# Four-layer graph neural network forward pass over a batch of graphs

A Trainium2 kernel in Tile, and a series of changes to it. Each change is traced through the code, then its result is given.

Each graph's 512 nodes stand as four blocks of 128 partitions, and `network(b)` is a generator that carries one graph through `layer0`, `layer1`, `layer2` and `layer3`. The closing loop starts one graph per round and advances the live generators in turn, so several graphs sit in different layers; in the first two rounds `prepare()` also builds masks, score vectors and the layer 2 adjacency. TensorE does transposes and matmuls into eight PSUM banks, ScalarE does exponentials, tanh and copies, VectorE does reductions and fused elementwise work, and GpSimd takes powers and broadcast adds. Constants live in `cst`, the N × N working matrices in `big`, node features in `wk` and small statistics in `sm`; the framework derives every semaphore from the tile accesses and hands a slot on once its previous tile has been read.

## The inputs

The reference program's inputs, by name, type and shape:

~~~text
x: float32 [32, 512, 128]
adj: float32 [512, 512]
L0_gnn_a: float32 [256, 1]
L1_gnn_Wp: float32 [128, 128]
L1_gnn_bp: float32 [128]
L1_gnn_a_src: float32 [128]
L1_gnn_a_dst: float32 [128]
L1_gnn_gat_g: float32 [128]
L1_gnn_gat_b: float32 [128]
L1_gnn_eps: float32 [1]
L1_gnn_W1: float32 [128, 128]
L1_gnn_b1: float32 [128]
L1_gnn_mlp_g: float32 [128]
L1_gnn_mlp_b: float32 [128]
L1_gnn_W2: float32 [128, 128]
L1_gnn_b2: float32 [128]
L2_gnn_W: float32 [2, 128, 128]
L2_gnn_e: float32 [1, 256]
L2_gnn_bias: float32 [128]
L3_gnn_W: float32 [128, 128]
L3_gnn_a_src: float32 [128, 1]
L3_gnn_a_dst: float32 [128, 1]
~~~

## The kernel

This version passes the check below.

~~~python
from contextlib import ExitStack
import concourse.bass as bass
import concourse.tile as tile
from concourse import mybir
from concourse.masks import make_identity
from concourse._compat import with_exitstack
F32 = mybir.dt.float32
AF = mybir.ActivationFunctionType
ALU = mybir.AluOpType
P = 128
LEAKY = 0.2
LN_EPS = 1e-5
L0_EPS = 1e-14
FILL = -3.0e38
LOWEST = -3.4e38
L2_NEG = 9.0e15
STAGE = "stage"
@with_exitstack
def tile_gnn_stack(
    ctx: ExitStack,
    tc: tile.TileContext,
    x,
    adj,
    l0_a,
    l1_wp,
    l1_bp,
    l1_a_src,
    l1_a_dst,
    l1_gat_g,
    l1_gat_b,
    l1_eps,
    l1_w1,
    l1_b1,
    l1_mlp_g,
    l1_mlp_b,
    l1_w2,
    l1_b2,
    l2_w,
    l2_e,
    l2_bias,
    l3_w,
    l3_a_src,
    l3_a_dst,
    out,
):
    nc = tc.nc
    B, N, D = x.shape
    NB = N // P
    ME = l2_e.shape[1]
    NK = ME // P
    PSUM = bass.MemoryType.PSUM
    cst = ctx.enter_context(tc.tile_pool(name="cst", bufs=1))
    big = ctx.enter_context(tc.tile_pool(name="big", bufs=1))
    wk = ctx.enter_context(tc.tile_pool(name="wk", bufs=2))
    sm = ctx.enter_context(tc.tile_pool(name="sm", bufs=3))
    ps = ctx.enter_context(tc.tile_pool(name="ps", bufs=2, space=PSUM))
    def const(shape, name):
        return cst.tile(shape, F32, tag=name, name=name)
    def bank(tag, bufs=2):
        return ps.tile([P, 512], F32, tag=tag, name=f"ps_{tag}", bufs=bufs)
    def blk(c):
        return slice(c * P, (c + 1) * P)
    def blocks(t):
        return t.rearrange("p (c d) -> p c d", c=NB)
    def pairs(tag):
        t = big.tile([P, NB, N], F32, tag=tag, name=tag, bufs=2)
        return [t[:, c, :] for c in range(NB)]
    def chunk(tag):
        return big.tile([P, N], F32, tag=tag, name=tag, bufs=3)
    adj_n = pairs("e1")
    for c in range(NB):
        (nc.sync, nc.scalar)[c % 2].dma_start(adj_n[c], adj[blk(c), :])
    def load_x(b):
        t = wk.tile([P, NB, D], F32, tag="x0", name="x0", bufs=3)
        nc.sync.dma_start(t, x[b].rearrange("(c p) d -> p c d", p=P))
        return t
    def column(src, name):
        t = const([P, 1], name)
        nc.gpsimd.dma_start(t, src)
        return t
    def as_column(v):
        return v.rearrange("(p o) -> p o", o=1)
    def row_bc(v, name):
        t = const([P, D], name)
        nc.gpsimd.dma_start(t, v.partition_broadcast(P))
        return t
    def matrix(src, name):
        t = const([P, D], name)
        nc.sync.dma_start(t, src)
        return t
    a_i = column(l0_a[0:P, :], "a_i")
    a_j = column(l0_a[P : 2 * P, :], "a_j")
    ident = const([P, P], "ident")
    make_identity(nc, ident)
    ones = const([P, P], "ones")
    nc.gpsimd.memset(ones, 1.0)
    nhalf = const([P, NB], "nhalf")
    nc.gpsimd.memset(nhalf, -0.5)
    phalf = const([P, 1], "phalf")
    nc.gpsimd.memset(phalf, 0.5)
    def features(tag, bufs=2):
        return wk.tile([P, N], F32, tag=tag, name=tag, bufs=bufs)
    def scratch():
        return features("t2", 3)[:, 0:P]
    def replicated(col, t):
        nc.vector.tensor_scalar(t, ones, col, None, ALU.mult)
        return t
    a_i_rep = replicated(a_i, const([P, P], "a_i_rep"))
    a_j_rep = replicated(a_j, const([P, P], "a_j_rep"))
    adj_t = const([P, NB, N], "adj_t")
    for j in range(NB):
        pt = bank("tr")
        for c in range(NB):
            nc.tensor.transpose(pt[:, blk(c)], adj_n[c][:, blk(j)], ident)
        nc.vector.tensor_copy(adj_t[:, j, :], pt)
    C = {}
    def prepare_l1():
        wp = matrix(l1_wp, "wp")
        w1 = matrix(l1_w1, "w1")
        w2 = matrix(l1_w2, "w2")
        bp_col = column(as_column(l1_bp), "bp_col")
        asrc = column(as_column(l1_a_src), "l1_asrc")
        adst = column(as_column(l1_a_dst), "l1_adst")
        eps = column(l1_eps.partition_broadcast(P), "l1_eps")
        C["mlp_g"] = column(as_column(l1_mlp_g), "mlp_g")
        C["mlp_b"] = column(as_column(l1_mlp_b), "mlp_b")
        for k, v in (("bp", l1_bp), ("gat_g", l1_gat_g), ("gat_b", l1_gat_b), ("b1", l1_b1), ("b2", l1_b2)):
            C[k] = row_bc(v, k + "_bc")
        C["wp"], C["w1"], C["w2"] = wp, w1, w2
        vecs = score_vectors(wp, asrc, adst, "l1")
        C["l1_ws"], C["l1_wd_rep"] = vecs
        both = const([P, 1], "l1_both")
        nc.vector.tensor_tensor(both, asrc, adst, ALU.add)
        bp_rep = replicated(bp_col, scratch())
        pc = bank("sm", 1)
        nc.tensor.matmul(pc[:, 0:1], bp_rep, both, start=True, stop=True)
        C["l1_sbias"] = const([P, 1], "l1_sbias")
        nc.vector.tensor_copy(C["l1_sbias"], pc[:, 0:1])
        eps1 = const([P, 1], "eps1")
        nc.vector.tensor_scalar(eps1, eps, 1.0, None, ALU.add)
        a1t = const([P, NB, N], "a1t")
        nc.gpsimd.tensor_copy(a1t, adj_t)
        for c in range(NB):
            nc.vector.scalar_tensor_tensor(
                a1t[:, c, blk(c)], ident, eps1, adj_t[:, c, blk(c)], ALU.mult, ALU.add
            )
        C["a1t"] = a1t
        mask1 = const([P, NB, N], "mask1")
        for c in range(NB):
            nc.vector.tensor_scalar(mask1[:, c, :], adj_n[c], 0.0, FILL, ALU.is_le, ALU.mult)
        C["mask1"] = mask1
    def score_vectors(w, asrc, adst, name):
        pt = bank("tr")
        nc.tensor.transpose(pt[:, 0:P], w, ident)
        wt = scratch()
        nc.vector.tensor_copy(wt, pt[:, 0:P])
        pv = bank("sm", 1)
        nc.tensor.matmul(pv[:, 0:1], wt, asrc, start=True, stop=True)
        nc.tensor.matmul(pv[:, 1:2], wt, adst, start=True, stop=True)
        v = const([P, 2], name + "_wsd")
        nc.vector.tensor_copy(v, pv[:, 0:2])
        return v[:, 0:1], replicated(v[:, 1:2], const([P, P], name + "_wd_rep"))
    def prepare_l3():
        w3 = matrix(l3_w, "w3")
        asrc = column(l3_a_src, "l3_asrc")
        adst = column(l3_a_dst, "l3_adst")
        C["w3"] = w3
        C["l3_ws"], C["l3_wd_rep"] = score_vectors(w3, asrc, adst, "l3")
        mask3 = const([P, NB, N], "mask3")
        nc.gpsimd.tensor_copy(mask3, C["mask1"])
        for c in range(NB):
            own = chunk("g")[:, 0:P]
            nc.vector.tensor_tensor(own, adj_n[c][:, blk(c)], ident, ALU.add)
            nc.vector.tensor_scalar(mask3[:, c, blk(c)], own, 0.0, FILL, ALU.is_le, ALU.mult)
        C["mask3"] = mask3
    def prepare_l2():
        C["w2_0"] = matrix(l2_w[0], "l2_w0")
        C["w2_1"] = matrix(l2_w[1], "l2_w1")
        C["l2_bias"] = row_bc(l2_bias, "l2_bias_bc")
        e_cols = const([P, NK], "e_cols")
        nc.gpsimd.dma_start(e_cols, l2_e.rearrange("o (c p) -> p (o c)", p=P))
        e_last = const([P, 1], "e_last")
        nc.gpsimd.dma_start(e_last, l2_e[0, ME - 1 : ME].partition_broadcast(P))
        kiota = const([P, ME], "kiota")
        nc.gpsimd.iota(kiota, [[1, ME]], 0, 0, allow_small_or_imprecise_dtypes=True)
        kcol = const([P, NK], "kcol")
        nc.gpsimd.iota(kcol, [[P, NK]], 1, 1, allow_small_or_imprecise_dtypes=True)
        before = scratch()
        nc.gpsimd.affine_select(
            out=before, in_=ones, compare_op=ALU.is_gt, fill=0.0, base=0,
            pattern=[[1, P]], channel_multiplier=-1,
        )
        m = pairs("nm")
        q = pairs("e3")
        for c in range(NB):
            nc.vector.tensor_scalar(m[c], adj_n[c], 0.0, None, ALU.is_gt)
            nc.vector.tensor_tensor_scan(q[c], m[c], m[c], 0.0, ALU.add, ALU.max)
        yield
        po = bank("sm", 1)
        for c in range(NB):
            nc.tensor.matmul(po[:, c : c + 1], before, q[c][:, N - 1 : N], start=True, stop=c == 0)
            for d in range(c):
                nc.tensor.matmul(po[:, c : c + 1], ones, q[d][:, N - 1 : N], start=False, stop=d == c - 1)
        off = const([P, NB], "off")
        nc.vector.tensor_copy(off, po[:, 0:NB])
        end = const([P, NB], "end")
        for c in range(NB):
            nc.vector.tensor_tensor(end[:, c : c + 1], off[:, c : c + 1], q[c][:, N - 1 : N], ALU.add)
        rows = [t[:, 0:ME] for t in pairs("e3")]
        for c in range(NB):
            upto = chunk("g")[:, 0:ME]
            nc.vector.tensor_scalar(upto, kiota, end[:, c : c + 1], None, ALU.is_lt)
            nc.vector.scalar_tensor_tensor(rows[c], kiota, off[:, c : c + 1], upto, ALU.is_ge, ALU.mult)
        rows_t = []
        for kc in range(NK):
            pt = bank("tr")
            for c in range(NB):
                nc.tensor.transpose(pt[:, blk(c)], rows[c][:, blk(kc)], ident)
            t = features("t2", 3)
            nc.vector.tensor_copy(t, pt)
            rows_t.append(t)
        yield
        for c in range(NB):
            nc.vector.tensor_scalar(q[c], q[c], off[:, c : c + 1], float(2 * ME), ALU.add, ALU.min)
            nc.vector.tensor_tensor(q[c], q[c], m[c], ALU.mult)
        cols = pairs("nm")
        for kc in range(NK):
            pq = bank("mm")
            for c in range(NB):
                nc.tensor.matmul(pq, rows[c][:, blk(kc)], q[c], start=c == 0, stop=c == NB - 1)
            nc.vector.tensor_scalar(cols[kc], pq, kcol[:, kc : kc + 1], e_cols[:, kc : kc + 1], ALU.is_equal, ALU.mult)
        yield
        diag = const([P, NB, P], "l2_diag")
        zs = const([P, NB], "l2_z")
        mx = const([P, NB], "l2_mx")
        for c in range(NB):
            pv = bank("mm")
            for kc in range(NK):
                nc.tensor.matmul(pv, rows_t[kc][:, blk(c)], cols[kc], start=kc == 0, stop=kc == NK - 1)
            nc.vector.tensor_scalar(q[c], q[c], ME + 0.5, e_last, ALU.is_gt, ALU.mult)
            nc.vector.tensor_tensor(q[c], pv, q[c], ALU.add)
            nc.vector.tensor_scalar(m[c], m[c], 1.0, L2_NEG, ALU.subtract, ALU.mult)
            nc.vector.tensor_tensor_reduce(
                q[c], q[c], m[c], 1.0, LOWEST, ALU.add, ALU.max, mx[:, c : c + 1]
            )
        nmx = const([P, NB], "l2_nmx")
        nc.vector.tensor_scalar(nmx, mx, -1.0, None, ALU.mult)
        for c in range(NB):
            nc.scalar.activation(q[c], q[c], AF.Exp, bias=nmx[:, c : c + 1], accum_out=zs[:, c : c + 1])
        rz = const([P, NB], "l2_rz")
        nc.vector.reciprocal(rz, zs)
        for c in range(NB):
            nc.vector.tensor_scalar(q[c], q[c], rz[:, c : c + 1], None, ALU.mult)
            nc.vector.tensor_tensor(diag[:, c, :], q[c][:, blk(c)], ident, ALU.mult)
            nc.vector.tensor_tensor(q[c][:, blk(c)], q[c][:, blk(c)], diag[:, c, :], ALU.subtract)
        yield
        rest_t = const([P, NB, N], "l2_rest_t")
        for j in range(NB):
            pt = bank("tr")
            for c in range(NB):
                nc.tensor.transpose(pt[:, blk(c)], q[c][:, blk(j)], ident)
            nc.scalar.copy(rest_t[:, j, :], pt)
        C["l2_diag"], C["l2_rest_t"] = diag, rest_t
    def moments(y, name):
        st = sm.tile([P, NB, 6], F32, tag="st", name="st" + name, bufs=6)
        mv = sm.tile([P, NB, 2], F32, tag="mv" + name, name="mv" + name)
        for c in range(NB):
            nc.vector.bn_stats(st[:, c, :], y[:, c, :])
        for c in range(NB):
            nc.vector.bn_aggr(mv[:, c, :], st[:, c, :])
        return mv
    def rsqrt(v, name):
        r = sm.tile([P, NB], F32, tag="rs" + name, name="rs" + name)
        nc.gpsimd.tensor_tensor(r, v, nhalf, ALU.pow)
        return r
    def rstd_of(mv, name):
        ve = sm.tile([P, NB], F32, tag="ve" + name, name="ve" + name)
        nc.gpsimd.tensor_scalar(ve, mv[:, :, 1], LN_EPS, None, ALU.add)
        return rsqrt(ve, name)
    def normalise(dst, y, mv, r):
        for c in range(NB):
            nc.vector.tensor_scalar(
                dst[:, c, :], y[:, c, :], mv[:, c, 0:1], r[:, c : c + 1], ALU.subtract, ALU.mult
            )
    def layer_norm(dst, y, name):
        mv = moments(y, name)
        normalise(dst, y, mv, rstd_of(mv, name))
    def transposed(xb, name, engine):
        pt = bank("tr")
        for c in range(NB):
            nc.tensor.transpose(pt[:, blk(c)], xb[:, c, :], ident)
        t = wk.tile([P, N], F32, tag="xt", name="xt" + name, bufs=3)
        engine(t, pt)
        return t
    def node_scalars(xt, col):
        pn = bank("sm", 1)
        for c in range(NB):
            nc.tensor.matmul(pn[:, c : c + 1], xt[:, blk(c)], col, start=True, stop=True)
        return pn[:, 0:NB]
    def add_bc(dst, t, row, engine, op=ALU.add):
        engine.tensor_tensor(dst, t, row.unsqueeze(1).to_broadcast([P, NB, D]), op)
    def masked_softmax(xt, s, wd_rep, mask, name):
        pd = bank("bc", 3)
        nc.tensor.matmul(pd, wd_rep, xt, start=True, stop=True)
        slope = features("t1", 3)
        nc.scalar.mul(slope, pd, LEAKY)
        e = pairs("e" + name)
        mx = sm.tile([P, NB], F32, tag="mx" + name, name="mx" + name)
        nmx = sm.tile([P, NB], F32, tag="nmx" + name, name="nmx" + name)
        z = sm.tile([P, NB], F32, tag="z" + name, name="z" + name)
        for c in range(NB):
            g = chunk("g")
            nc.gpsimd.tensor_tensor(g, slope, mask[:, c, :], ALU.add)
            t = e[c]
            nc.scalar.activation(t, pd, AF.Relu, bias=s[:, c : c + 1], scale=1.0 - LEAKY)
            nc.vector.tensor_tensor_reduce(t, t, g, 1.0, LOWEST, ALU.add, ALU.max, mx[:, c : c + 1])
        nc.vector.tensor_scalar(nmx, mx, -1.0, None, ALU.mult)
        for c in range(NB):
            nc.scalar.activation(e[c], e[c], AF.Exp, bias=nmx[:, c : c + 1], accum_out=z[:, c : c + 1])
        return e, z
    def node_tile(tag, bufs=2):
        return wk.tile([P, NB, D], F32, tag=tag, name=tag, bufs=bufs)
    def layer0(xb):
        xt = transposed(xb, "0", nc.scalar.copy)
        p_s = bank("bc", 3)
        nc.tensor.matmul(p_s, a_i_rep, xt, start=True, stop=True)
        p_t = bank("bc", 3)
        nc.tensor.matmul(p_t, a_j_rep, xt, start=True, stop=True)
        pn = node_scalars(xt, a_j)
        st = sm.tile([P, 2, 6], F32, tag="st", name="st0e", bufs=6)
        mv = sm.tile([P, 2, 2], F32, tag="mv0e", name="mv0e")
        for k, p in enumerate((p_s, p_t)):
            nc.vector.bn_stats(st[:, k, :], p)
            nc.vector.bn_aggr(mv[:, k, :], st[:, k, :])
        tot = sm.tile([P, 2], F32, tag="tot0", name="tot0")
        nc.vector.tensor_tensor(tot, mv[:, 0, :], mv[:, 1, :], ALU.add)
        var = sm.tile([P, 1], F32, tag="var0", name="var0")
        nc.gpsimd.tensor_scalar(var, tot[:, 1:2], L0_EPS, None, ALU.add)
        r = sm.tile([P, 1], F32, tag="r0", name="r0")
        nc.gpsimd.tensor_tensor(r, var, nhalf[:, 0:1], ALU.pow)
        sd = sm.tile([P, 1], F32, tag="sd0", name="sd0")
        nc.gpsimd.tensor_tensor(sd, var, phalf, ALU.pow)
        tb = sm.tile([P, NB], F32, tag="tb0", name="tb0")
        nc.vector.tensor_scalar(tb, pn, tot[:, 0:1], sd, ALU.subtract, ALU.add)
        yield
        z = sm.tile([P, NB], F32, tag="z0", name="z0")
        e = pairs("e0")
        for j in range(NB):
            t = e[j]
            nc.vector.scalar_tensor_tensor(t, p_s, tb[:, j : j + 1], adj_t[:, j, :], ALU.add, ALU.mult)
            nc.vector.scalar_tensor_tensor(t, t, LEAKY, t, ALU.mult, ALU.max)
            nc.scalar.activation(t, t, AF.Exp, scale=r, accum_out=z[:, j : j + 1])
        yield
        rz = sm.tile([P, NB], F32, tag="rz0", name="rz0")
        nc.vector.reciprocal(rz, z)
        xs = node_tile("xs0")
        for j in range(NB):
            nc.vector.tensor_scalar(xs[:, j, :], xb[:, j, :], rz[:, j : j + 1], None, ALU.mult)
        po = bank("mm")
        for c in range(NB):
            for j in range(NB):
                nc.tensor.matmul(po[:, blk(c)], e[j][:, blk(c)], xs[:, j, :], start=j == 0, stop=j == NB - 1)
        yield
        y = node_tile("y", 3)
        nc.scalar.activation(y, blocks(po), AF.Tanh, scale=0.5)
        nc.gpsimd.tensor_scalar(y, y, 0.5, 0.5, ALU.mult, ALU.add)
        nc.gpsimd.tensor_tensor(y, y, xb, ALU.add)
        x1 = node_tile("x1", 4)
        layer_norm(x1, y, "0")
        return x1
    def layer1(xb):
        xt = transposed(xb, "1", nc.scalar.copy)
        ph = bank("mm")
        for c in range(NB):
            nc.tensor.matmul(ph[:, blk(c)], xt[:, blk(c)], C["wp"], start=True, stop=True)
        h = node_tile("h1")
        add_bc(h, blocks(ph), C["bp"], nc.vector)
        s = sm.tile([P, NB], F32, tag="s1", name="s1")
        nc.vector.tensor_scalar(s, node_scalars(xt, C["l1_ws"]), C["l1_sbias"], 1.0 - LEAKY, ALU.add, ALU.mult)
        yield
        e, z = masked_softmax(xt, s, C["l1_wd_rep"], C["mask1"], "1")
        yield STAGE
        nm = pairs("nm")
        for j in range(NB):
            pt = bank("tr")
            for c in range(NB):
                nc.tensor.transpose(pt[:, blk(c)], e[c][:, blk(j)], ident)
            nc.vector.tensor_tensor(nm[j], pt, adj_t[:, j, :], ALU.mult)
        yield
        po = bank("mm")
        for c in range(NB):
            for j in range(NB):
                nc.tensor.matmul(po[:, blk(c)], nm[j][:, blk(c)], h[:, j, :], start=j == 0, stop=j == NB - 1)
        o = blocks(po)
        mv = moments(o, "1g")
        ve = sm.tile([P, NB], F32, tag="ve1g", name="ve1g")
        nc.vector.tensor_tensor(ve, z, z, ALU.mult)
        nc.vector.scalar_tensor_tensor(ve, ve, LN_EPS, mv[:, :, 1], ALU.mult, ALU.add)
        hg = node_tile("hg1")
        normalise(hg, o, mv, rsqrt(ve, "1g"))
        add_bc(hg, hg, C["gat_g"], nc.gpsimd, ALU.mult)
        add_bc(hg, hg, C["gat_b"], nc.gpsimd)
        nc.vector.tensor_scalar(hg, hg, 0.0, None, ALU.max)
        hb = node_tile("hb1")
        add_bc(hb, hg, C["b2"], nc.gpsimd)
        yield STAGE
        pg = bank("mm")
        for j in range(NB):
            nc.tensor.matmul(pg, hg[:, j, :], C["a1t"][:, j, :], start=j == 0, stop=j == NB - 1)
        gt = features("t1", 3)
        nc.scalar.copy(gt, pg)
        pz = bank("mm")
        for c in range(NB):
            nc.tensor.matmul(pz[:, blk(c)], gt[:, blk(c)], C["w1"], start=True, stop=True)
        zz = node_tile("zz1")
        add_bc(zz, blocks(pz), C["b1"], nc.vector)
        layer_norm(zz, zz, "1z")
        yield
        pt = bank("tr")
        for c in range(NB):
            nc.tensor.transpose(pt[:, blk(c)], zz[:, c, :], ident)
        zt = features("t1", 3)
        nc.scalar.activation(zt, pt, AF.Relu, bias=C["mlp_b"], scale=C["mlp_g"])
        px = bank("mm")
        for c in range(NB):
            nc.tensor.matmul(px[:, blk(c)], zt[:, blk(c)], C["w2"], start=True, stop=True)
        y = node_tile("y", 3)
        nc.vector.tensor_tensor(y, blocks(px), hb, ALU.add)
        nc.vector.scalar_tensor_tensor(y, y, 0.0, xb, ALU.max, ALU.add)
        x2 = node_tile("x2")
        layer_norm(x2, y, "1")
        return x2
    def layer2(xb):
        py = bank("mm")
        for j in range(NB):
            nc.tensor.matmul(py, xb[:, j, :], C["l2_rest_t"][:, j, :], start=j == 0, stop=j == NB - 1)
        rt = features("t2", 3)
        nc.scalar.copy(rt, py)
        pd = bank("mm")
        for c in range(NB):
            nc.tensor.matmul(pd[:, blk(c)], xb[:, c, :], C["l2_diag"][:, c, :], start=True, stop=True)
        dt = features("t2", 3)
        nc.scalar.copy(dt, pd)
        xbias = node_tile("xbias2")
        add_bc(xbias, xb, C["l2_bias"], nc.gpsimd)
        yield
        po = bank("mm")
        for c in range(NB):
            nc.tensor.matmul(po[:, blk(c)], rt[:, blk(c)], C["w2_1"], start=True, stop=False)
            nc.tensor.matmul(po[:, blk(c)], dt[:, blk(c)], C["w2_0"], start=False, stop=True)
        y = node_tile("y", 3)
        nc.vector.tensor_tensor(y, blocks(po), xbias, ALU.add)
        x3 = node_tile("x3", 3)
        layer_norm(x3, y, "2")
        return x3
    def layer3(xb, b):
        xt = transposed(xb, "3", nc.scalar.copy)
        s = sm.tile([P, NB], F32, tag="s3", name="s3")
        nc.vector.tensor_scalar(s, node_scalars(xt, C["l3_ws"]), 1.0 - LEAKY, None, ALU.mult)
        yield
        e, z = masked_softmax(xt, s, C["l3_wd_rep"], C["mask3"], "3")
        yield STAGE
        nm = pairs("nm")
        for j in range(NB):
            pt = bank("tr")
            for c in range(NB):
                nc.tensor.transpose(pt[:, blk(c)], e[c][:, blk(j)], ident)
            nc.scalar.copy(nm[j], pt)
        yield
        py = bank("mm")
        for j in range(NB):
            nc.tensor.matmul(py, xb[:, j, :], nm[j], start=j == 0, stop=j == NB - 1)
        yt = features("t1", 3)
        nc.scalar.copy(yt, py)
        po = bank("mm")
        for c in range(NB):
            nc.tensor.matmul(po[:, blk(c)], yt[:, blk(c)], C["w3"], start=True, stop=True)
        rz = sm.tile([P, NB], F32, tag="rz3", name="rz3")
        nc.vector.reciprocal(rz, z)
        o = node_tile("o3")
        for c in range(NB):
            nc.vector.tensor_scalar(o[:, c, :], po[:, blk(c)], rz[:, c : c + 1], None, ALU.mult)
        yield
        ex = node_tile("y", 3)
        nc.vector.tensor_scalar(ex, o, 0.0, None, ALU.min)
        nc.scalar.activation(ex, ex, AF.Exp)
        y = node_tile("y", 3)
        nc.vector.scalar_tensor_tensor(y, o, 0.0, ex, ALU.max, ALU.add)
        nc.vector.scalar_tensor_tensor(y, y, -1.0, xb, ALU.add, ALU.add)
        x4 = node_tile("x4")
        layer_norm(x4, y, "3")
        nc.sync.dma_start(out[b].rearrange("(c p) d -> p c d", p=P), x4)
        yield
    X = {}
    def prepare():
        prepare_l1()
        yield STAGE
        yield from prepare_l2()
        prepare_l3()
    def network(b):
        x1 = yield from layer0(X.pop(b))
        yield STAGE
        x2 = yield from layer1(x1)
        yield STAGE
        x3 = yield from layer2(x2)
        yield STAGE
        yield from layer3(x3, b)
    ahead = 2
    for b in range(min(ahead, B)):
        X[b] = load_x(b)
    live = [prepare()]
    b = 0
    while live or b < B:
        if b + ahead < B:
            X[b + ahead] = load_x(b + ahead)
        if b < B:
            live.append(network(b))
        b += 1
        running = list(live)
        while running:
            for g in list(running):
                said = next(g, "end")
                if said is not None:
                    running.remove(g)
                if said == "end":
                    live.remove(g)
_INS = [
    "x", "adj", "L0_gnn_a", "L1_gnn_Wp", "L1_gnn_bp", "L1_gnn_a_src", "L1_gnn_a_dst", "L1_gnn_gat_g",
    "L1_gnn_gat_b", "L1_gnn_eps", "L1_gnn_W1", "L1_gnn_b1", "L1_gnn_mlp_g", "L1_gnn_mlp_b", "L1_gnn_W2",
    "L1_gnn_b2", "L2_gnn_W", "L2_gnn_e", "L2_gnn_bias", "L3_gnn_W", "L3_gnn_a_src", "L3_gnn_a_dst",
]
def kernel(**inputs):
    import numpy as np
    import concourse.bacc as bacc
    from concourse.bass_utils import run_bass_kernel_spmd
    nc = bacc.Bacc("TRN2", target_bir_lowering=False, num_devices=1)
    arrays, args = {}, []
    for name in _INS:
        a = np.ascontiguousarray(inputs[name])
        arrays[f"in_{name}"] = a
        args.append(nc.dram_tensor(f"in_{name}", a.shape, mybir.dt.from_np(a.dtype), kind="ExternalInput").ap())
    shape = inputs["x"].shape
    args.append(nc.dram_tensor("out", shape, F32, kind="ExternalOutput").ap())
    with tile.TileContext(nc) as tc:
        tile_gnn_stack(tc, *args)
    r = run_bass_kernel_spmd(nc, [arrays], core_ids=[0])
    return r.results[0]["out"]
~~~

## The check

Each version is built for the chip and then run in the instruction-level simulator with its race detector on. The run must end, and the outputs must be finite and agree with the reference within bounds. A version can fail by a data race (a PSUM bank conflict among them), a semaphore race, a deadlock, NaN or inf, wrong values, a read of memory that it has not written, or a refusal by the build. The simulator fills memory that was never written with NaN and refuses most reads of bytes that still belong to an earlier tile. Tile gives a tile its slot at its first write; tiles of one tag take their slots in the order in which the code first writes them, while other ready work may be reordered; a deadlock over slots is found when the kernel is built.

## Change 1, to the kernel above

This one passes the check and is taken as given; some later changes start from it.

~~~diff
--- before.py
+++ after.py
@@ -152,7 +152,7 @@
     def score_vectors(w, asrc, adst, name):
         pt = bank("tr")
         nc.tensor.transpose(pt[:, 0:P], w, ident)
-        wt = scratch()
+        wt = const([P, P], name + "_wt")
         nc.vector.tensor_copy(wt, pt[:, 0:P])
         pv = bank("sm", 1)
         nc.tensor.matmul(pv[:, 0:1], wt, asrc, start=True, stop=True)
@@ -320,6 +320,8 @@
         return e, z
     def node_tile(tag, bufs=2):
         return wk.tile([P, NB, D], F32, tag=tag, name=tag, bufs=bufs)
+    def features(tag, bufs=2):
+        return wk.tile([P, N], F32, tag=tag, name=tag, bufs=bufs)
     def layer0(xb):
         xt = transposed(xb, "0", nc.scalar.copy)
         p_s = bank("bc", 3)
@@ -327,7 +329,7 @@
         p_t = bank("bc", 3)
         nc.tensor.matmul(p_t, a_j_rep, xt, start=True, stop=True)
         pn = node_scalars(xt, a_j)
-        st = sm.tile([P, 2, 6], F32, tag="st", name="st0e", bufs=6)
+        st = sm.tile([P, 2, 6], F32, tag="st0e", name="st0e")
         mv = sm.tile([P, 2, 2], F32, tag="mv0e", name="mv0e")
         for k, p in enumerate((p_s, p_t)):
             nc.vector.bn_stats(st[:, k, :], p)
~~~

## Change 2, on top of change 1

~~~diff
--- before.py
+++ after.py
@@ -98,15 +98,12 @@
     nc.gpsimd.memset(nhalf, -0.5)
     phalf = const([P, 1], "phalf")
     nc.gpsimd.memset(phalf, 0.5)
-    def features(tag, bufs=2):
-        return wk.tile([P, N], F32, tag=tag, name=tag, bufs=bufs)
-    def scratch():
-        return features("t2", 3)[:, 0:P]
-    def replicated(col, t):
+    def replicated(col, name):
+        t = const([P, P], name)
         nc.vector.tensor_scalar(t, ones, col, None, ALU.mult)
         return t
-    a_i_rep = replicated(a_i, const([P, P], "a_i_rep"))
-    a_j_rep = replicated(a_j, const([P, P], "a_j_rep"))
+    a_i_rep = replicated(a_i, "a_i_rep")
+    a_j_rep = replicated(a_j, "a_j_rep")
     adj_t = const([P, NB, N], "adj_t")
     for j in range(NB):
         pt = bank("tr")
@@ -131,7 +128,7 @@
         C["l1_ws"], C["l1_wd_rep"] = vecs
         both = const([P, 1], "l1_both")
         nc.vector.tensor_tensor(both, asrc, adst, ALU.add)
-        bp_rep = replicated(bp_col, scratch())
+        bp_rep = replicated(bp_col, "bp_rep")
         pc = bank("sm", 1)
         nc.tensor.matmul(pc[:, 0:1], bp_rep, both, start=True, stop=True)
         C["l1_sbias"] = const([P, 1], "l1_sbias")
@@ -159,7 +156,7 @@
         nc.tensor.matmul(pv[:, 1:2], wt, adst, start=True, stop=True)
         v = const([P, 2], name + "_wsd")
         nc.vector.tensor_copy(v, pv[:, 0:2])
-        return v[:, 0:1], replicated(v[:, 1:2], const([P, P], name + "_wd_rep"))
+        return v[:, 0:1], replicated(v[:, 1:2], name + "_wd_rep")
     def prepare_l3():
         w3 = matrix(l3_w, "w3")
         asrc = column(l3_a_src, "l3_asrc")
@@ -185,7 +182,7 @@
         nc.gpsimd.iota(kiota, [[1, ME]], 0, 0, allow_small_or_imprecise_dtypes=True)
         kcol = const([P, NK], "kcol")
         nc.gpsimd.iota(kcol, [[P, NK]], 1, 1, allow_small_or_imprecise_dtypes=True)
-        before = scratch()
+        before = const([P, P], "before")
         nc.gpsimd.affine_select(
             out=before, in_=ones, compare_op=ALU.is_gt, fill=0.0, base=0,
             pattern=[[1, P]], channel_multiplier=-1,
@@ -262,7 +259,7 @@
             nc.scalar.copy(rest_t[:, j, :], pt)
         C["l2_diag"], C["l2_rest_t"] = diag, rest_t
     def moments(y, name):
-        st = sm.tile([P, NB, 6], F32, tag="st", name="st" + name, bufs=6)
+        st = sm.tile([P, NB, 6], F32, tag="st" + name, name="st" + name)
         mv = sm.tile([P, NB, 2], F32, tag="mv" + name, name="mv" + name)
         for c in range(NB):
             nc.vector.bn_stats(st[:, c, :], y[:, c, :])
~~~

The change removes the early `features` and `scratch`, gives `bp_rep` and `before` their own `cst` buffers, makes `replicated` allocate its tile, and gives `moments` one `st` tag per name. Two things are to be checked: whether every remaining call of `features` or `scratch` runs with that name bound, and whether the added `cst` buffers and per-name `st` slots fit in SBUF.

`def features` now stands only between `node_tile` and `layer0`. Its callers, such as `t = features("t2", 3)` in `prepare_l2`, run only from `said = next(g, "end")`, after every `def`. `scratch` has no caller left: `wt`, `bp_rep` and `before` come from `const`. Every name is bound.

Copying a 512-column bank into `adj_t[:, j, :]` makes N = 512 and NB = 4; tiles are padded to 32 bytes. Per partition, `big` takes 4 tags × 2 × 8,192 + 3 × 2,048 = 71,680 bytes, and `wk` 40 buffers × 2,048 = 81,920. `cst` holds five tiles of 8,192, `l2_diag` at 2,048, 22 tiles of 512, 26 of 32 and `kiota`: 55,104 + 4·ME.

The Trainium skill's SBUF page gives about 208 KiB usable, about 212,800 bytes, so about 4,100 − 4·ME remain. `sm`, the last SBUF pool opened, needs 3 × 96 for each of six `st` names, 3 × 64 for `st0e` and 35 tags × 96: 5,280 bytes. It fits for no ME, so the build refuses the pool.

Verdict: the build refuses it.

Result: the version was refused by the build.

~~~text
ValueError: Not enough space for pool "sm" with 5.15625 kb per partition, max_allocated=0 in MemoryType.SB. There was 3.03125 kb per partition left
  Pool allocated at kernel.py:55
  line 544, in kernel: tile_gnn_stack(tc, *args)
~~~

## Change 3, to the kernel above

~~~diff
--- before.py
+++ after.py
@@ -185,7 +185,7 @@
         nc.gpsimd.iota(kiota, [[1, ME]], 0, 0, allow_small_or_imprecise_dtypes=True)
         kcol = const([P, NK], "kcol")
         nc.gpsimd.iota(kcol, [[P, NK]], 1, 1, allow_small_or_imprecise_dtypes=True)
-        before = scratch()
+        before = const([P, P], "before")
         nc.gpsimd.affine_select(
             out=before, in_=ones, compare_op=ALU.is_gt, fill=0.0, base=0,
             pattern=[[1, P]], channel_multiplier=-1,
~~~

The change moves `before` in `prepare_l2` from a rotating `t2` slot to a buffer of its own in `cst`. Two things are to be checked: whether the extra `cst` buffer fits in SBUF beside the other pools, and whether the tiles left on `t2`, `rows_t` among them, each find a slot whose previous tile's last reader does not depend on them.

Copying a 512-column bank into `adj_t[:, j, :]` makes N = 512 and NB = 4. Per partition, `big` takes 71,680 bytes (four `pairs` tags of 2 × 8,192, `g` of 3 × 2,048), `wk` 40 × 2,048 = 81,920, `sm` 3,936, and `cst` 53,056 + 4·ME plus 512 for `before`. `rows_t` keeps ME / 128 tiles of `t2` live through the `pv` loop, and the passing kernel holds them in three slots, so ME ≤ 384. The sum is at most 212,640 bytes, inside the about 208 KiB that the Trainium skill's SBUF page calls usable.

`t2` now serves layer 1's `wt`, `bp_rep`, `rows_t`, layer 3's `wt`, then `rt` and `dt`. The first two are read by matmuls in `prepare_l1`. `rows_t` ends at the `pv` matmuls, inside `prepare_l2`, before `prepare_l3` asks for `wt`. Each graph's `rt` and `dt` end at its `po` matmuls, coded before the next graph's `rt`. Each slot wait points at earlier code that needs neither the waiting `t2` tile nor one after it.

Verdict: it passes the check.

Result: the version passed the check.

## Change 4, to the kernel above

~~~diff
--- before.py
+++ after.py
@@ -190,8 +190,8 @@
             out=before, in_=ones, compare_op=ALU.is_gt, fill=0.0, base=0,
             pattern=[[1, P]], channel_multiplier=-1,
         )
-        m = pairs("nm")
-        q = pairs("e3")
+        m = [chunk("nm") for c in range(NB)]
+        q = [chunk("e3") for c in range(NB)]
         for c in range(NB):
             nc.vector.tensor_scalar(m[c], adj_n[c], 0.0, None, ALU.is_gt)
             nc.vector.tensor_tensor_scan(q[c], m[c], m[c], 0.0, ALU.add, ALU.max)
@@ -206,7 +206,7 @@
         end = const([P, NB], "end")
         for c in range(NB):
             nc.vector.tensor_tensor(end[:, c : c + 1], off[:, c : c + 1], q[c][:, N - 1 : N], ALU.add)
-        rows = [t[:, 0:ME] for t in pairs("e3")]
+        rows = [chunk("e3")[:, 0:ME] for c in range(NB)]
         for c in range(NB):
             upto = chunk("g")[:, 0:ME]
             nc.vector.tensor_scalar(upto, kiota, end[:, c : c + 1], None, ALU.is_lt)
~~~

The change allocates `m`, `q` and `rows` in `prepare_l2` as `NB` separate `chunk` tiles on tags `nm` and `e3` instead of one `pairs` tile each. Two things are to be checked: whether `nm` and `e3` have slots for all the chunks that must be live together, and whether sharing these tags between `chunk` and `pairs`, with different shapes and `bufs`, leaves the pool within SBUF.

Copying a 512-column bank into `adj_t[:, j, :]` makes N = 512 and NB = 4, so `m` and `q` are four chunks each on three slots. `m[0]` is last read by `tensor_tensor_reduce`, which depends through `pv`, `cols` and `off` on `q[3]`, the scan of `m[3]`; `m[3]` would wait for a slot that only work behind it frees. That circle belongs to slot assignment, which follows tracing.

`chunk` declares `bufs=3` and `pairs` declares `bufs=2`, both in `big`. Tiles of different shapes may share a tag at the largest size, but a tag has one slot count. In the first round `prepare` stops at its `STAGE` and `layer0` uses only `e0`. In the second, the first segment of `prepare_l2` sets `nm` and `e3` to 3, and `rows` agrees. Its third segment reaches `cols = pairs("nm")`, asking for 2.

`layer1` reaches its own `pairs("nm")` only after a later `STAGE`, and layer 3's `pairs("e" + name)` comes later still. The build therefore refuses the kernel at `cols`, while tracing.

Verdict: the build refuses it.

Result: the version was refused by the build.

~~~text
AssertionError: In a pool, same tags must have the same bufs, align_bytes and offset, but bufs 2 != 3 or align_bytes 32 != 32 or offset None != None for nm
  line 522, in tile_gnn_stack: said = next(g, "end")
  line 498, in prepare: yield from prepare_l2()
  line 226, in prepare_l2: cols = pairs("nm")
  line 66, in pairs: t = big.tile([P, NB, N], F32, tag=tag, name=tag, bufs=2)
~~~

## Change 5, to the kernel above

~~~diff
--- before.py
+++ after.py
@@ -327,7 +327,7 @@
         p_t = bank("bc", 3)
         nc.tensor.matmul(p_t, a_j_rep, xt, start=True, stop=True)
         pn = node_scalars(xt, a_j)
-        st = sm.tile([P, 2, 6], F32, tag="st", name="st0e", bufs=6)
+        st = sm.tile([P, 2, 6], F32, tag="st0e", name="st0e")
         mv = sm.tile([P, 2, 2], F32, tag="mv0e", name="mv0e")
         for k, p in enumerate((p_s, p_t)):
             nc.vector.bn_stats(st[:, k, :], p)
~~~

The change moves the `st` tile of `layer0` from the shared tag `st` with six buffers to its own tag `st0e` at the default depth of `sm`. Two things are to be checked: whether each `st0e` tile's `bn_aggr` reads finish before its slot is written again, and whether the additional `st0e` slots fit in SBUF beside the six that `st` keeps.

`nc.vector.bn_stats(st[:, k, :], p)` writes each half of the tile and `nc.vector.bn_aggr(mv[:, k, :], st[:, k, :])` reads it, for k = 0 and 1, with no `yield` between. The framework tracks the read after the write and orders it by semaphore. `sm` was opened with `bufs=3`, so the fourth `layer0` rewrites a slot only after the first one's second `bn_aggr`. That read is earlier code and needs nothing from the fourth graph, so the wait closes no circle.

The tile is 2 × 6 × 4 = 48 bytes, padded to 64, so `st0e` adds 3 × 64 = 192. With N = 512 and NB = 4, `big` takes 71,680 bytes per partition, `wk` 40 × 2,048 = 81,920, `cst` 53,056 + 4·ME and `sm` 3,936 + 192, its six `st` slots of 96 included. `rows` cuts ME columns out of 512, so ME ≤ 512 and the sum is at most 212,832. The Trainium skill's SBUF page leaves about 208 KiB usable.

Verdict: it passes the check.

Result: the version passed the check.

## Change 6, on top of change 1

~~~diff
--- before.py
+++ after.py
@@ -152,7 +152,7 @@
     def score_vectors(w, asrc, adst, name):
         pt = bank("tr")
         nc.tensor.transpose(pt[:, 0:P], w, ident)
-        wt = const([P, P], name + "_wt")
+        wt = scratch()
         nc.vector.tensor_copy(wt, pt[:, 0:P])
         pv = bank("sm", 1)
         nc.tensor.matmul(pv[:, 0:1], wt, asrc, start=True, stop=True)
~~~

The change returns `wt` in `score_vectors` from its own `cst` buffer to a `t2` slot obtained through `scratch`. Two things are to be checked: whether `wt` can always get one of the three `t2` slots without waiting on a reader that depends on it, and whether `scratch` and the twice-defined `features` resolve to a tile of the right shape, tag and `bufs` when `score_vectors` runs.

In code order `t2` serves layer 1's `wt`, `bp_rep`, `before`, `rows_t`, layer 3's `wt`, then `rt` and `dt`. Layer 1's `wt` meets three empty slots, and its readers are the two matmuls into `pv`, which besides `wt` need only `asrc`, `adst` and the `sm` bank. Layer 3's `wt` is requested in `prepare_l3`, after `yield from prepare_l2()` has ended. By then the last readers of `bp_rep` (the `pc` matmul), of `before` (the `po` matmuls) and of `rows_t` (the `pv` matmuls) are already coded, and none uses `l3_ws` or `l3_wd_rep`, which only `layer3` reads. So no slot that `wt` waits for depends on `wt`.

`scratch` looks up `features` when it is called. `score_vectors` runs only under `next(g, "end")`, after both definitions, so the second one answers. Both bodies return a `[P, N]` tile with the given tag and `bufs`; `features("t2", 3)[:, 0:P]` is 128 columns, exactly what `tensor_copy` fills and the matmuls read. `rows_t`, `rt` and `dt` also ask for `t2` with 3, and two 512-byte `cst` buffers disappear.

Verdict: it passes the check.

Result: the version passed the check.

## Change 7, on top of change 6

~~~diff
--- before.py
+++ after.py
@@ -329,7 +329,7 @@
         p_t = bank("bc", 3)
         nc.tensor.matmul(p_t, a_j_rep, xt, start=True, stop=True)
         pn = node_scalars(xt, a_j)
-        st = sm.tile([P, 2, 6], F32, tag="st0e", name="st0e")
+        st = sm.tile([P, 2, 6], F32, tag="st", name="st0e", bufs=6)
         mv = sm.tile([P, 2, 2], F32, tag="mv0e", name="mv0e")
         for k, p in enumerate((p_s, p_t)):
             nc.vector.bn_stats(st[:, k, :], p)
~~~

The change returns the `st` tile of `layer0` from its own tag `st0e` to the tag `st`, shared with `moments` at six buffers. Two things are to be checked: whether six `st` slots, taken in code order by `layer0` and every `moments` call, are released without a circular wait, and whether the `[P, 2, 6]` and `[P, NB, 6]` tiles can share slots without reading each other's bytes.

In `layer0` the two `bn_stats` writes and two `bn_aggr` reads of `st` stand together with no `yield` between; `moments` does the same with NB of each. So in code, each `st` tile's last reader precedes the next request on the tag, whichever generator makes it. The seventh tile waits for the `bn_aggr` reads of the first, which lie in earlier code and need no later `st` tile. The `mv` tiles those reads fill are consumed by `tot`, `ve` or `normalise` before the next `yield` too, so their slots also come free by earlier code. No circle forms.

A `[P, 2, 6]` tile is 48 bytes per partition and a `[P, NB, 6]` tile, NB = 4, is 96; the shared slot takes the larger. `layer0` reads only `st[:, 0, :]` and `st[:, 1, :]`, both just written, and `moments` reads the four slices it wrote, so no byte of an earlier tile is read. Both requests say `bufs=6`, so the tag has one count, and dropping `st0e` frees 3 × 64 = 192 bytes of `sm`.

Verdict: it passes the check.

Result: the version passed the check.
